# A change to a kernel

A Trainium2 kernel in Tile. Each change is traced through the code before it is run; then its result is given, and at the end why.

## The inputs

From the reference program:

~~~python
kernel_name = 'mk_macaron_d1_jaxref_r4_72aa84'
_drawn_inputs = setup_inputs
def setup_inputs(seed: int=0):
    np.random.seed(seed)
    _w = jnp.asarray
    def _L0_attn_setup():
        import jax, jax.numpy as jnp
        import numpy as np
        B, S, D = (2, 512, 512)
        N_HEADS, N_KV_HEADS = (16, 4)
        HEAD_DIM = D // N_HEADS
        def _apply_rope(xh, positions):
            Dh = xh.shape[-1]
            half = Dh // 2
            freqs = 1.0 / 10000.0 ** (jnp.arange(half, dtype=jnp.float32) / half)
            angles = positions[:, None].astype(jnp.float32) * freqs[None, :]
            cos, sin = (jnp.cos(angles), jnp.sin(angles))
            xp = xh.reshape(*xh.shape[:-1], half, 2)
            x0, x1 = (xp[..., 0], xp[..., 1])
            r0 = x0 * cos - x1 * sin
            r1 = x0 * sin + x1 * cos
            return jnp.stack([r0, r1], axis=-1).reshape(xh.shape)
        key = jax.random.key(seed)
        ks = jax.random.split(key, 5)
        x = jax.random.normal(ks[0], (B, S, D), dtype=jnp.float32)
        W_q = jax.random.normal(ks[1], (D, D), dtype=jnp.float32) * 0.02
        W_k = jax.random.normal(ks[2], (D, N_KV_HEADS * HEAD_DIM), dtype=jnp.float32) * 0.02
        W_v = jax.random.normal(ks[3], (D, N_KV_HEADS * HEAD_DIM), dtype=jnp.float32) * 0.02
        W_o = jax.random.normal(ks[4], (D, D), dtype=jnp.float32) * 0.02
        return {'x': x, 'W_q': W_q, 'W_k': W_k, 'W_v': W_v, 'W_o': W_o}
    _L0_attn_in = _L0_attn_setup()
    def _L0_ffn_setup():
        import jax, jax.numpy as jnp
        import numpy as np
        def _sparsify_2to4(h):
            B, S, I = h.shape
            g = h.reshape(B, S, I // 4, 4)
            a = jnp.abs(g)
            _, idx = jax.lax.top_k(a, 2)
            pos = jnp.arange(4)
            mask = (pos == idx[..., 0:1]) | (pos == idx[..., 1:2])
            return (g * mask.astype(g.dtype)).reshape(B, S, I)
        key = jax.random.key(seed)
        k1, k2, k3, k4 = jax.random.split(key, 4)
        B, S, H, I = (4, 512, 512, 2048)
        x = jax.random.normal(k1, (B, S, H), dtype=jnp.float32)
        w_gate = jax.random.normal(k2, (H, I), dtype=jnp.float32) / np.sqrt(H)
        w_up = jax.random.normal(k3, (H, I), dtype=jnp.float32) / np.sqrt(H)
        w_down = jax.random.normal(k4, (I, H), dtype=jnp.float32) / np.sqrt(I)
        return {'x': x, 'w_gate': w_gate, 'w_up': w_up, 'w_down': w_down}
    _L0_ffn_in = _L0_ffn_setup()
    _d = {'L0_attn_x': _L0_attn_in['x'], 'L0_attn_W_q': _L0_attn_in['W_q'], 'L0_attn_W_k': _L0_attn_in['W_k'], 'L0_attn_W_v': _L0_attn_in['W_v'], 'L0_attn_W_o': _L0_attn_in['W_o'], 'L0_ffn_w_gate': _L0_ffn_in['w_gate'], 'L0_ffn_w_up': _L0_ffn_in['w_up'], 'L0_ffn_w_down': _L0_ffn_in['w_down']}
    _x0 = _d['L0_attn_x']
    _d['L0_attn_x'] = jax.random.normal(jax.random.fold_in(jax.random.key(seed), 1), (8, 512, 512), dtype=_x0.dtype)
    del _x0
    return _d
def setup_inputs(seed=0):
    import zlib
    import numpy as np
    out = dict(_drawn_inputs(seed))
    spreads = {}
    factors = {'L0_attn_W_q': 8.0, 'L0_attn_W_k': 8.0, 'L0_attn_W_v': 5.002, 'L0_attn_W_o': 5.093}
    for name, (base, spread) in spreads.items():
        noise = np.random.default_rng([zlib.crc32(name.encode()), seed]).standard_normal(out[name].shape)
        drawn = base * np.exp(spread * noise) if base else spread * noise
        out[name] = jnp.asarray(drawn.astype(out[name].dtype))
    for name, factor in factors.items():
        out[name] = (out[name] * factor).astype(out[name].dtype)
    return out
~~~

## The kernel

This version passes the check below. Parts that the changes do not touch are left out, as marked.

~~~python
import math
from collections import deque
from contextlib import ExitStack
from functools import partial
import concourse.bass as bass
import concourse.tile as tile
from concourse import mybir
from concourse._compat import with_exitstack
from concourse.masks import make_identity
FP = mybir.dt.float32
BF = mybir.dt.bfloat16
AF = mybir.ActivationFunctionType
ALU = mybir.AluOpType
AX = mybir.AxisListType
PSUM = bass.MemoryType.PSUM
P = 128
N_HEADS, N_KV, HD = 16, 4, 32
EPS = 1e-5
SWAP = [i ^ 1 for i in range(32)]
# ... lines 20 to 32 left out
):
    nc = tc.nc
    B, S, D = x.shape
    ND = D // P
    NT = S // P
    NCH = w_gu.shape[0]
    KV = N_KV * HD
    HALF = S // 2
# ... lines 41 to 43 left out
    xtp = ctx.enter_context(tc.tile_pool(name="xtp", bufs=2))
# ... lines 45 to 48 left out
    cp = ctx.enter_context(tc.tile_pool(name="cp", bufs=2))
# ... lines 50 to 52 left out
    qkvp = ctx.enter_context(tc.tile_pool(name="qkvp", bufs=1))
    pp = ctx.enter_context(tc.tile_pool(name="pp", bufs=2))
    xnp = ctx.enter_context(tc.tile_pool(name="xnp", bufs=4))
# ... lines 56 to 58 left out
    ps_sc = ctx.enter_context(tc.tile_pool(name="ps_sc", bufs=1, space=PSUM))
    ps_acc = ctx.enter_context(tc.tile_pool(name="ps_acc", bufs=1, space=PSUM))
    ctx.enter_context(tc.manual_schedule())
    tokens = []
    for b in range(B):
        between = [dram.tile([S, D], FP, name=f"x{i}_{b}") for i in (1, 2)]
        tokens.append([x[b], *between, out[b]])
    def load_x(b, i):
        xb = xp.tile([P, NT, D], FP, tag="x", name="x")
        for t in range(NT):
            nc.sync.dma_start(out=xb[:, t, :], in_=tokens[b][i][t * P : (t + 1) * P, :])
        return xb
    Q11, Q12, Q22, Q21 = range(4)
    gu_sums = [dram.tile([P, 4, 2, ND // 2, P], FP, name=f"gu_{i}") for i in range(2 * NCH)]
    def load_gu(i, made):
        w = wgp.tile([P, 4, 2, ND // 2, P], FP, tag="w", name="w")
        t = wgp.tile([P, 4, 2, ND // 2, P], FP, tag="t", name="t")
        if made:
# ... lines 77 to 81 left out
        return w, t
    xs = {(0, 0): load_x(0, 0)}
    gu = {(0, 0, 0): load_gu(0, False)}
    ident = const.tile([P, P], FP, name="ident")
    make_identity(nc, ident)
    minus_half = const.tile([P, 1], FP, name="minus_half")
    nc.vector.memset(minus_half, -0.5)
    ones = const.tile([P, P], BF, name="ones")
    nc.vector.memset(ones, 1.0)
    ones32 = const.tile([P, HD], FP, name="ones32")
    nc.vector.memset(ones32, 1.0)
    dummy = const.tile([P, 2], FP, name="dummy")
    nc.vector.memset(dummy, 0.0)
# ... lines 95 to 120 stand in the diff
        def tile(self, shape, dtype, name):
            ensure(self.uses.popleft())
            self.uses.append([])
            return self.pool.tile(shape, dtype, tag=self.tag, name=name)
        def used(self, entry, back=0):
            self.uses[-1 - back].append(entry)
            return entry
    p_slots = Slots(pp, "p", 2)
    w_slots = Slots(work, "w", 2)
    row_slots = Slots(cp, "row", 2)
    corner_slots = Slots(cp, "corner", 2)
    wa_slots = Slots(wap, "wa", 1)
    sc_slots = Slots(ps_sc, "sc", 1)
    acc_slots = Slots(ps_acc, "acc", 1)
    banks = deque([i, [], 0.0] for i in range(3))
# ... lines 136 to 166 stand in the diff
            if xb is None:
                nc.sync.dma_start(out=xn[t], in_=src[t * P : (t + 1) * P, :])
        mv = small.tile([P, NT, 2], FP, tag="mv", name="mv")
        rs = small.tile([P, 4, NT], FP, tag="rs", name="rs")
        def moments(t):
            st = small.tile([P, 6], FP, tag="st", name="st")
            nc.vector.bn_stats(out=st, in_=xn[t] if xb is None else xb[:, t, :])
            nc.vector.bn_aggr(out=mv[:, t, :], in_=st)
        def scales(ts):
            at = slice(ts[0], ts[-1] + 1)
            va, r0, q, nb = (rs[:, i, at] for i in range(4))
            nc.gpsimd.tensor_scalar(va, mv[:, at, 1], EPS, None, ALU.add)
            nc.gpsimd.tensor_tensor(r0, va, minus_half.to_broadcast([P, len(ts)]), ALU.pow)
            for _ in range(2):
                nc.gpsimd.tensor_tensor(q, r0, r0, ALU.mult)
                nc.gpsimd.tensor_tensor(q, q, va, ALU.mult)
                nc.gpsimd.tensor_scalar(q, q, -0.5, 1.5, ALU.mult, ALU.add)
                nc.gpsimd.tensor_tensor(r0, r0, q, ALU.mult)
            nc.gpsimd.tensor_tensor(nb, mv[:, at, 0], r0, ALU.mult)
# ... lines 186 to 221 stand in the diff
            function(AF.Sqrt)
            for t in range(NT + 1):
                if t < NT:
                    moments(t)
                    va = rs[:, 0, t : t + 1]
                    nc.vector.tensor_scalar(va, mv[:, t, 1:2], EPS, None, ALU.add)
                    nc.scalar.activation(va, va, AF.Sqrt)
                if t:
                    i = t - 1
                    nc.vector.reciprocal(rs[:, 1, i : i + 1], rs[:, 0, i : i + 1])
                    nc.vector.tensor_scalar(
                        xn[i], xb[:, i, :], mv[:, i, 0:1], rs[:, 1, i : i + 1], ALU.subtract, ALU.mult
                    )
# ... lines 235 to 289 stand in the diff
                if half == 0:
                    nc.gpsimd.tensor_tensor(sums[:, 2], h11, h12, ALU.add)
                else:
                    nc.gpsimd.tensor_tensor(sums[:, 1], h21, h22, ALU.add)
                    nc.gpsimd.tensor_tensor(sums[:, 0], h11, h22, ALU.add)
                    nc.gpsimd.tensor_tensor(h12, h12, h22, ALU.subtract)
                    nc.gpsimd.tensor_tensor(h21, h21, h11, ALU.subtract)
            thin["halves"] = half + 1
    def step():
        us, ready = thin["next"]
        thin["next"] = next(thin["steps"], None)
        takes("dve", us, ready)
    def need(halves):
        while thin["halves"] < halves and thin["next"]:
            step()
    def begin(steps):
        while thin["next"]:
            step()
        thin["steps"] = steps
        thin["next"] = next(steps)
# ... lines 310 to 312 left out
    PRODUCTS = (
        ("11", "12-22", ((0, 1, 1), (1, 1, 1))),
        ("11+12", "22", ((0, 0, -1), (0, 1, 1))),
        ("22", "21-11", ((0, 0, 1), (1, 0, 1))),
        ("21+22", "11", ((1, 0, 1), (1, 1, -1))),
        ("11+22", "11+22", ((0, 0, 1), (1, 1, 1))),
        ("12-22", "21+22", ((0, 0, 1),)),
        ("21-11", "11+12", ((1, 1, 1),)),
    )
    SUMS = ("11+22", "12-22", "21-11", "11+12", "21+22")
    combined = {
        (g, name): dram.tile([P, 4, HD2], FP, name=f"wd_{g}_{i}")
        for g in range(NCH // 2)
        for i, name in enumerate(SUMS)
    }
    def combine_down():
# ... lines 329 to 336 stand in the diff
                op = ALU.add if name[2] == "+" else ALU.subtract
# ... lines 338 to 346 stand in the diff
        if (g, name) in combined:
            nc.sync.dma_start(out=w, in_=combined[g, name])
        else:
            i = int(name[0]) - 1
            for q in range(2):
                nc.sync.dma_start(
                    out=w[:, 2 * q : 2 * q + 2, :], in_=w_down[2 * g + q][:, i::2, i * HD2 : (i + 1) * HD2]
                )
# ... lines 355 to 360 stand in the diff
                nc.sync.dma_start(out=done[t * P : (t + 1) * P, :], in_=xb[:, t, :])
        def products(hs, g):
            operands = []
            def load():
                if len(operands) < len(PRODUCTS):
                    operands.append(down_weights(g, PRODUCTS[len(operands)][1]))
            def product(i):
                name, _, quarters = PRODUCTS[i]
                y = Bank([P, 2, HD2], "y")
                for t in range(2):
                    for n in range(4):
                        h, e = hs[n // 2]
                        if name in ("11+22", "21+22", "11+12"):
                            part = e[:, ("11+22", "21+22", "11+12").index(name), n % 2, :]
                        else:
                            row, col = int(name[0]) - 1, int(name[1]) - 1
                            part = h[:, 2 * (n % 2) + col, row * HALF : (row + 1) * HALF]
                        nc.tensor.matmul(
                            out=y.tile[:, t, :],
                            lhsT=part[:, t * P : (t + 1) * P],
                            rhs=operands[i][:, n, :],
# ... lines 382 to 388 stand in the diff
                    to = xb[:, 2 * half : 2 * half + 2, side * HD2 : (side + 1) * HD2]
                    nc.vector.scalar_tensor_tensor(to, y.tile, 0.5 * sign, to, ALU.mult, ALU.add)
# ... lines 391 to 397 stand in the diff
            return [(1 if i < 2 else 2, partial(product, i)) for i in range(len(PRODUCTS))]
        def down(h, w, c, t):
            xb = xs[b, final]
            y = Bank([P, D], "y")
            for r in range(4):
# ... lines 403 to 412 stand in the diff
            n = cols.stop - cols.start
            for m in range(2):
                ps = Bank([P, n], "gu")
                for k in range(ND):
                    q = ((Q11, Q12), (Q21, Q22))[r % 2][k // 2]
# ... lines 418 to 437 stand in the diff
                            out=bank.tile[:, m, :],
                            lhsT=lhs[:, m, k, :],
                            rhs=rhs[:, k, :],
                            start=(first and m == 0 and k == 0),
# ... lines 442 to 452 stand in the diff
            x = Bank([P, 2, HALF], "x")
# ... lines 454 to 460 stand in the diff
            yield 0.5
            product(x, sums[:, 1], ts[:, 1], False, end)
            end = at_right = copied(right, x.tile)
            yield 0.5
            product(v, sums[:, 3], b22, False, at_corner)
            v.free(end=add(right, v, at_right))
            yield 0.5
# ... lines 468 to 476 stand in the diff
            at_left = add(left, z, 0.0)
            z.free(end=at_left)
# ... lines 479 to 491 stand in the diff
                nc.vector.tensor_tensor(t[:, j], a, b, op)
# ... lines 493 to 499 stand in the diff
                    (2, w[:, Q11], w[:, Q21], ALU.subtract),
                    (3, w[:, Q12], t[:, 1], ALU.subtract),
                )
            ]
        opens = (b, final) == blocks[0]
        hs, last_one = [], []
        for c in range(NCH):
            plain = last and c >= NCH - 2
            h = hp.tile([P, 4, S], FP, tag="h", name="h")
            if plain:
                w_plain = p_slots.tile([P, 4, D], FP, "w_plain")
                nc.sync.dma_start(out=w_plain, in_=w_down[c])
                e = None
# ... lines 513 to 521 left out
            if last and c == NCH - 1:
                ws = [gu.pop((b, final, 2 * c))[0], load_gu(2 * c + 1, False)[0]]
# ... lines 524 to 529 left out
            else:
                for pair in range(2):
                    i = 2 * c + pair
                    w, sums = gu.pop((b, final, i))
                    ready = gu_made.pop(i, ())
                    following = after(b, final, i)
                    nb, nf, ni = following
                    same = (nb, nf) == (b, final)
                    if not (last and ni == 2 * NCH - 1):
                        gu[following] = load_gu(ni, not (opens and same or last and ni >= 2 * NCH - 2))
                    if opens and i == 0:
                        gu_made[0] = combine_gu(0, w, sums)
                        groups = (g for r in range(2) for g in hidden(h, w, r, slice(0, S)))
                        last_one = gu_made.pop(0)
                    else:
                        groups = woven(h, w, sums, 2 * pair, ready, last_one)
                    for k, g in enumerate(groups):
                        yield g
                        if k == 3 and opens and same:
# ... lines 549 to 554 stand in the diff
            if c == 0 and (b, final) not in xs:
                for entries in written.values():
                    ensure(entries)
                xs[b, final] = load_x(b, 2 if final else 0)
            hs.append((h, e))
            if plain:
                owed.extend((1 + t // 2, partial(down, h, w_plain, c, t)) for t in range(NT))
            elif c % 2:
                owed.extend(products(hs[-2:], c // 2))
    heads = [slice(kv * HD, (kv + 1) * HD) for kv in range(N_KV)]
    def attention(b):
        ensure(written[b, 0])
        wa = wa_slots.tile([P, ND, D + 2 * KV], FP, "wqkv")
        for src, col in ((w_k, D), (w_q, 0), (w_v, D + KV)):
            nc.sync.dma_start(
                out=wa[:, :, col : col + src.shape[1]], in_=src.rearrange("(c p) n -> p c n", p=P)
            )
        cs = p_slots.tile([P, 4, S], FP, "cs")
        nc.sync.dma_start(out=cs[:, :2, :], in_=rope.rearrange("a p s -> p a s"))
        got = {}
        yield from layernorm_t(got, "xa", tokens[b][1])
        xT = got["xT"]
        qT = qkvp.tile([P, ND, S], FP, tag="qT", name="qT")
        kT = qkvp.tile([P, S], FP, tag="kT", name="kT")
        v = qkvp.tile([P, NT, KV], FP, tag="v", name="v")
        def projected(dst, col, scale):
            ps = Bank([P, S], "proj")
            for k in range(ND):
# ... lines 583 to 605 stand in the diff
            for k in range(ND):
                nc.tensor.matmul(
                    out=vps.tile[:, t, :],
                    lhsT=xT[:, k, t * P : (t + 1) * P],
                    rhs=wa[:, k, D + KV : D + 2 * KV],
                    start=(k == 0),
                    stop=(k == ND - 1),
# ... lines 613 to 623 stand in the diff
                nc.tensor.matmul(
# ... lines 625 to 647 stand in the diff
            p = p_slots.tile([P, N_KV, S], FP, "p")
            for kv, rows in enumerate(heads):
                nc.tensor.matmul(
                    out=st[:, kv, :], lhsT=kT[rows, t * P : (t + 1) * P], rhs=qT[rows, c, :], start=True, stop=False
                )
# ... lines 653 to 664 stand in the diff
                    out=ops[rows, :], lhsT=v[:, t, rows], rhs=p[:, kv, :], start=(t == 0), stop=(t == NT - 1)
                )
            takes("pe", 1.1)
        def summed(p, before):
# ... lines 669 to 731 stand in the diff
            for k in range(ND):
# ... lines 733 to 755 stand in the diff
            return b, final, i + 1
        return *blocks[blocks.index((b, final)) + 1], 0
    def place(b, i):
        return WIDTH * blocks.index((b, i))
    sides = [(9, 25, 3 * NCH, combine_down)]
    for b, i in blocks[1:]:
        sides.append((place(b, i) - 12, place(b, i) - 2, NORM, partial(layernorm_t, normed[b, i], "xf", tokens[b][2 * i])))
    before = 0
    for b in range(B):
        left = place(B - 1, 1) - 13 - before
        first = max(before, place(b, 0) + WIDTH + 16)
        if first % WIDTH > 17:
            first += WIDTH - first % WIDTH
        last = min(place(b, 1) - 13, max(before + left / (B - b), first + 1.4 * WIDTH))
        assert last - first > ATTENTION * 0.8
        sides.append((first, last, ATTENTION, partial(attention, b)))
        before = last
    sides.sort(key=lambda s: s[0])
# ... lines 774 to 798 stand in the diff
    freqs = np.float32(1.0) / np.float32(10000.0) ** (np.arange(half, dtype=np.float32) / np.float32(half))
    angles = np.arange(seq, dtype=np.float32)[None, :] * np.repeat(freqs, 2)[:, None]
    sign = np.where(np.arange(HD) % 2 == 0, np.float32(-1), np.float32(1))[:, None]
    tables = np.stack([np.cos(angles), sign * np.sin(angles)])
    return np.ascontiguousarray(np.tile(tables, (1, P // HD, 1)).astype(np.float32))
def kernel(**inputs):
    import numpy as np
    import concourse.bacc as bacc
    from concourse.bass_utils import run_bass_kernel_spmd
    def given(name):
        return np.asarray(inputs[name])
    x = given("L0_attn_x")
    B, S, D = x.shape
# ... lines 812 to 815 left out
    gate_up = np.stack([gate_up[:, :, place, half] for place, half in ((0, 0), (0, 1), (1, 1), (1, 0))], axis=3)
    w_down = given("L0_ffn_w_down")
    laid_out = {
# ... lines 819 to 825 left out
        "rope": _rope_tables(S),
# ... lines 827 to 829 left out
    for name, a in laid_out.items():
        a = np.ascontiguousarray(a)
        arrays[f"in_{name}"] = a
        args.append(nc.dram_tensor(f"in_{name}", a.shape, mybir.dt.from_np(a.dtype), kind="ExternalInput").ap())
    args.append(nc.dram_tensor("out_0", (B, S, D), FP, kind="ExternalOutput").ap())
# ... lines 835 to 838 left out
~~~

## The check

Each version is built for the chip and then run in the instruction-level simulator with its race detector on. The run must end, and the outputs must be finite and agree with the reference within bounds. A version can fail by a data race, a semaphore race, a deadlock, NaN or inf, wrong values, a read of memory that it has not written, or a refusal by the build. The simulator fills memory that was never written with NaN and refuses most reads of bytes that still belong to an earlier tile. Tile gives a tile its slot at its first write; tiles of one tag take their slots in the order in which the code first writes them, while other ready work may be reordered; a deadlock over slots is found when the kernel is built.

## Change 1, to the kernel above

~~~diff
--- before.py
+++ after.py
@@ -95,26 +95,35 @@
     z = const.tile([P, NT, N_KV, HD], BF, name="z")
     nc.vector.memset(z, 0.0)
     identb = const.tile([P, P], BF, name="identb")
+    HEARD, TOLD = 0.2, 0.15
     at = {"pe": 0.0, "dve": 0.0, "act": 0.0}
-    put_off = deque()
+    urgent, put_off = deque(), deque()
     def takes(engine, us, ready=0.0):
         at[engine] = max(at[engine], ready) + us
         return at[engine]
+    def pe_heard():
+        return at["pe"] + HEARD
     class Later:
-        def __init__(self, us, does, ready=0.0):
-            self.us, self.does, self.ready, self.end = us, does, ready, None
+        def __init__(self, us, does, ready, queue):
+            self.us, self.does, self.ready, self.queue, self.end = us, does, ready, queue, None
         def run(self):
+            assert self.queue.popleft() is self
             self.does()
             self.end = takes("dve", self.us, self.ready)
-    def later(us, does, ready=None):
-        entry = Later(us, does, at["pe"] if ready is None else ready)
-        put_off.append(entry)
-        return entry
+        def fits(self, slack):
+            return max(at["dve"], self.ready) + self.us <= at["pe"] + slack
+    def later(us, does, ready=None, queue=put_off):
+        queue.append(Later(us, does, pe_heard() if ready is None else ready, queue))
+        return queue[-1]
+    def soon(us, does, ready=None):
+        return later(us, does, ready, urgent)
     def ensure(entries):
         for entry in entries:
             while entry.end is None:
-                put_off.popleft().run()
+                entry.queue[0].run()
         return max((entry.end for entry in entries), default=0.0)
+    def when(entries):
+        return max((math.inf if entry.end is None else entry.end for entry in entries), default=0.0)
     class Slots:
         def __init__(self, pool, tag, bufs):
             self.pool, self.tag, self.uses = pool, tag, deque([[] for _ in range(bufs)])
@@ -136,31 +145,33 @@
     class Bank:
         def __init__(self, shape, name, dtype=FP):
             self.slot = banks.popleft()
-            takes("pe", 0.0, max(self.slot[2], ensure(self.slot[1])))
+            takes("pe", 0.0, max(self.slot[2], ensure(self.slot[1])) + TOLD)
             self.slot[1:] = [], 0.0
             self.tile = ps_mm.tile(shape, dtype, tag=f"mm{self.slot[0]}", name=name)
         def free(self, entries=(), end=0.0):
             self.slot[1:] = list(entries), end
             banks.append(self.slot)
     def copied(dst, src):
-        act, dve = max(at["act"], at["pe"]) + 0.65, max(at["dve"], at["pe"]) + 0.75
-        if act < dve + 0.3:
+        act, dve = max(at["act"], pe_heard()) + 0.6, max(at["dve"], pe_heard()) + 0.62
+        if act < dve + 0.2:
             nc.scalar.copy(dst, src)
-            return takes("act", 0.65, at["pe"])
+            return takes("act", 0.6, pe_heard())
         nc.vector.tensor_copy(dst, src)
-        return takes("dve", 0.75, at["pe"])
+        return takes("dve", 0.62, pe_heard())
     def function(f):
         nc.scalar.activation(dummy[:, 1:2], dummy[:, 0:1], f)
-        takes("act", 1.5)
+        takes("act", 1.4)
     def transposed(parts):
         kind = parts[0].dtype
         tr = Bank([P, 4, P], "tr", kind)
         for c, part in enumerate(parts):
             nc.tensor.transpose(tr.tile[:, c, :], part, ident if kind == FP else identb)
-        takes("pe", 0.6)
+        takes("pe", 0.65 if kind == FP else 0.45)
         return tr
+    def now():
+        return 0.0
+    in_xT = []
     def layernorm_t(got, tag, src=None, xb=None):
-        got["xT"] = xT = xtp.tile([P, ND, S], FP, tag="xT", name="xT")
         xn = []
         for t in range(NT):
             xn.append(xnp.tile([P, D], FP, tag=tag, name="xn"))
@@ -186,36 +197,44 @@
             nc.gpsimd.tensor_scalar(nb, nb, -1.0, None, ALU.mult)
         def normalise(t):
             nc.scalar.activation(xn[t], xn[t], AF.Identity, bias=rs[:, 3, t : t + 1], scale=rs[:, 1, t : t + 1])
-            takes("act", 0.85)
+            takes("act", 0.82)
         def turn(t):
+            if t == 0:
+                assert len(in_xT) < 2
+                in_xT.append(got)
+                got["xT"] = xtp.tile([P, ND, S], FP, tag="xT", name="xT")
+            xT = got["xT"]
             tr = transposed([xn[t][:, c * P : (c + 1) * P] for c in range(ND)])
             nc.scalar.copy(xT[:, :, t * P : (t + 1) * P], tr.tile)
-            tr.free(end=takes("act", 0.65, at["pe"]))
+            tr.free(end=takes("act", 0.6, pe_heard()))
         def sums():
+            xT = got["xT"]
             (b11, b12), (b21, b22) = ([xT[:, 2 * i : 2 * i + 2, j * HALF : (j + 1) * HALF] for j in range(2)] for i in range(2))
             got["sums"] = ts = tp.tile([P, 4, 2, HALF], FP, tag="ts", name="ts")
             got["made"] = [
-                later(0.75, partial(nc.vector.tensor_tensor, ts[:, i], a, b, ALU.subtract), at["act"])
+                later(0.62, partial(nc.vector.tensor_tensor, ts[:, i], a, b, ALU.subtract), at["act"])
                 for i, a, b in ((0, b12, b11), (1, b22, ts[:, 0]), (2, b22, b12), (3, b21, ts[:, 1]))
             ]
         if xb is None:
-            yield
-            yield
-            found = [later(0.95, partial(moments, t)) for t in (0, 1)]
-            yield
-            found += [later(0.95, partial(moments, t)) for t in (2, 3)]
+            yield now
+            yield now
+            found = [soon(0.9, partial(moments, t)) for t in (0, 1)]
+            yield now
+            found += [soon(0.9, partial(moments, t)) for t in (2, 3)]
+            yield partial(when, found[:2])
             ensure(found[:2])
             scales((0, 1))
-            yield
+            yield partial(when, found)
             ensure(found)
             scales((2, 3))
-            yield
+            yield now
             for t in range(NT):
                 normalise(t)
-                yield
+                end = at["act"]
+                yield now if t < NT - 1 else lambda: end if len(in_xT) < 2 else None
             for t in range(NT):
                 turn(t)
-                yield
+                yield now
             if tag == "xf":
                 sums()
         else:
@@ -235,55 +254,57 @@
                     turn(i)
             function(AF.Silu)
             sums()
-    def fill(slack=0.2):
+    def fill(slack=HEARD):
         while True:
             steps = thin["next"]
-            if put_off and max(at["dve"], put_off[0].ready) + put_off[0].us <= at["pe"] + slack:
-                put_off.popleft().run()
-            elif steps and max(at["dve"], steps[1]) + steps[0] <= at["pe"] + slack:
+            for queue in (urgent, put_off):
+                if queue and queue[0].fits(slack):
+                    queue[0].run()
+                    break
+            else:
+                if not steps or max(at["dve"], steps[1]) + steps[0] > at["pe"] + slack:
+                    return
                 step()
-            else:
-                return
     thin = {"steps": iter(()), "next": None, "halves": 2}
     def keep_two_of_four(h, made, sums=None, halves=(0, 1)):
         thin["halves"] = halves[0]
         def magnitudes(half):
             a = sp.tile([P, 4, HALF], FP, tag="a", name="a")
             nc.scalar.activation(a, h[:, :, half * HALF : (half + 1) * HALF], AF.Abs)
-            takes("act", 1.1)
+            takes("act", 1.06, at["dve"])
             return a
         yield 0.0, at["pe"] + 2.0
         ensure(made)
         a = magnitudes(halves[0])
         for half in halves:
             hh = h[:, :, half * HALF : (half + 1) * HALF]
-            yield 0.8, at["act"]
+            yield 0.7, at["act"]
             m = sp.tile([P, 8, HALF], BF, tag="m", name="m")
             g01, g23, g02, g13, g03, g12, s0, s1 = (m[:, i, :] for i in range(8))
             nc.vector.tensor_tensor(m[:, 0:2, :], a[:, 0:4:2, :], a[:, 1:4:2, :], ALU.is_ge)
-            yield 0.9, 0.0
+            yield 0.72, 0.0
             nc.vector.tensor_tensor(m[:, 2:4, :], a[:, 0:2, :], a[:, 2:4, :], ALU.is_ge)
-            yield 0.9, 0.0
+            yield 0.7, 0.0
             nc.vector.tensor_tensor(g03, a[:, 0, :], a[:, 3, :], ALU.is_ge)
             nc.vector.tensor_tensor(g12, a[:, 1, :], a[:, 2, :], ALU.is_ge)
             if half != halves[-1]:
                 a = magnitudes(half + 1)
-            yield 0.5, 0.0
+            yield 0.4, 0.0
             nc.vector.tensor_tensor(s0, g01, g02, ALU.add)
             nc.vector.tensor_tensor(s1, g12, g13, ALU.add)
-            yield 0.5, 0.0
+            yield 0.4, 0.0
             nc.vector.tensor_tensor(s0, s0, g03, ALU.add)
             nc.vector.tensor_tensor(s1, s1, g01, ALU.subtract)
-            yield 0.5, 0.0
+            yield 0.4, 0.0
             nc.vector.tensor_tensor(g02, g02, g12, ALU.add)
             nc.vector.tensor_tensor(g03, g03, g13, ALU.add)
-            yield 0.5, 0.0
+            yield 0.4, 0.0
             nc.vector.tensor_tensor(g02, g23, g02, ALU.subtract)
             nc.vector.tensor_tensor(g03, g03, g23, ALU.add)
             for r, (s, op, n) in enumerate(
                 ((s0, ALU.is_ge, 2.0), (s1, ALU.is_ge, 1.0), (g02, ALU.is_ge, 0.0), (g03, ALU.is_le, 1.0))
             ):
-                yield 0.45, 0.0
+                yield 0.36, 0.0
                 nc.vector.scalar_tensor_tensor(hh[:, r, :], s, n, hh[:, r, :], op, ALU.mult)
             if sums is not None:
                 (h11, h21), (h12, h22) = ([h[:, i::2, :HALF], h[:, i::2, HALF:]] for i in range(2))
@@ -329,8 +350,8 @@
         for c in range(NCH):
             raw = p_slots.tile([P, 4, D], FP, "raw")
             nc.sync.dma_start(out=raw, in_=w_down[c])
-            yield
-            yield
+            yield now
+            yield now
             quarter = {f"{i + 1}{j + 1}": raw[:, i::2, j * HD2 : (j + 1) * HD2] for i in range(2) for j in range(2)}
             sums = wa_slots.tile([P, 6, 2, HD2], FP, "sums")
             def combine(i, name, c=c, quarter=quarter, sums=sums):
@@ -338,9 +359,9 @@
                 nc.vector.tensor_tensor(sums[:, i], quarter[name[:2]], quarter[name[3:]], op)
                 nc.sync.dma_start(out=combined[c // 2, name][:, c % 2 * 2 : c % 2 * 2 + 2, :], in_=sums[:, i])
             for i, name in enumerate(SUMS):
-                made = later(0.95, partial(combine, i, name))
+                made = later(0.7, partial(combine, i, name))
             p_slots.used(wa_slots.used(made))
-            yield
+            yield now
         ensure([made])
     def down_weights(g, name):
         w = wdp.tile([P, 4, HD2], FP, tag="wd", name="wd")
@@ -355,6 +376,7 @@
         return w
     def ffn(b, final, last):
         xT = normed[b, final]["xT"]
+        here = normed[b, final]
         done = tokens[b][3 if final else 1]
         def store(xb, ts):
             for t in ts:
@@ -382,7 +404,7 @@
                             start=(n == 0),
                             stop=(n == 3),
                         )
-                takes("pe", 3.45)
+                takes("pe", 3.69)
                 load()
                 xb = xs[b, final]
                 def add(half, side, sign, ends):
@@ -391,7 +413,7 @@
                     if ends and g == NCH // 2 - 1 and i >= 5:
                         store(xb, (0, 1) if i == 5 else (2, 3))
                 fill()
-                y.free([later(0.75, partial(add, *to, to == quarters[-1])) for to in quarters])
+                y.free([soon(0.62, partial(add, *to, to == quarters[-1])) for to in quarters])
                 written[b, final] = y.slot[1]
             for _ in range(3):
                 load()
@@ -403,10 +425,10 @@
                 nc.tensor.matmul(
                     out=y.tile, lhsT=h[:, r, t * P : (t + 1) * P], rhs=w[:, r, :], start=(r == 0), stop=(r == 3)
                 )
-            takes("pe", 3.45)
+            takes("pe", 3.62)
             fill()
             nc.vector.scalar_tensor_tensor(xb[:, t, :], y.tile, 0.5, xb[:, t, :], ALU.mult, ALU.add)
-            y.free(end=takes("dve", 0.75, at["pe"]))
+            y.free(end=takes("dve", 0.62, pe_heard()))
             if c == NCH - 1:
                 store(xb, (t,))
         def hidden(h, w, r, cols):
@@ -418,20 +440,20 @@
                     nc.tensor.matmul(
                         out=ps.tile, lhsT=w[:, q, m, k % 2, :], rhs=xT[:, k, cols], start=(k == 0), stop=(k == ND - 1)
                     )
-                takes("pe", 3.45 * n / S)
+                takes("pe", 3.62 * n / S)
                 fill()
                 if m == 0:
                     nc.scalar.activation(h[:, r, cols], ps.tile, AF.Silu)
-                    ps.free(end=takes("act", 0.65, at["pe"]))
+                    ps.free(end=takes("act", 0.6, pe_heard()))
                 else:
                     nc.vector.tensor_tensor(h[:, r, cols], h[:, r, cols], ps.tile, ALU.mult)
-                    ps.free(end=takes("dve", 0.75, max(at["pe"], at["act"])))
+                    ps.free(end=takes("dve", 0.62, max(pe_heard(), at["act"])))
                 yield n / S
         def woven(h, w, sums, r, made, last_one):
             ts = normed[b, final]["sums"]
             b11, b21, b22 = xT[:, 0:2, :HALF], xT[:, 2:4, :HALF], xT[:, 2:4, HALF:]
             def product(bank, lhs, rhs, first, ready=0.0):
-                takes("pe", 0.0, ready)
+                takes("pe", 0.0, ready + TOLD)
                 for m in range(2):
                     for k in range(2):
                         nc.tensor.matmul(
@@ -442,11 +464,11 @@
                             stop=(k == 1),
                             skip_group_check=True,
                         )
-                takes("pe", 1.75)
+                takes("pe", 1.83)
                 fill()
             def add(to, bank, ready):
                 nc.vector.tensor_tensor(to, bank.tile, to, ALU.add)
-                return takes("dve", 0.75, max(at["pe"], ready))
+                return takes("dve", 0.62, max(pe_heard(), ready))
             row = row_slots.tile([P, 2, S], FP, "row")
             corner = corner_slots.tile([P, 2, HALF], FP, "corner")
             left, right = row[:, :, :HALF], row[:, :, HALF:]
@@ -454,7 +476,7 @@
             product(x, w[:, Q11], b11, True)
             end = copied(left, x.tile)
             yield 0.5
-            takes("pe", 0.0, ensure(normed[b, final].pop("made", ())))
+            takes("pe", 0.0, ensure(normed[b, final].pop("made", ())) + TOLD)
             v = Bank([P, 2, HALF], "v")
             product(v, sums[:, 0], ts[:, 0], True, ensure(made))
             at_corner = copied(corner, v.tile)
@@ -468,9 +490,9 @@
             product(x, sums[:, 2], ts[:, 2], False, end)
             end = add(corner, x, at_corner)
             nc.scalar.activation(h[:, r + 1, HALF:], corner[:, 0, :], AF.Silu)
-            takes("act", 0.45, end)
+            takes("act", 0.4, end)
             multiply = partial(nc.vector.tensor_tensor, h[:, r + 1, HALF:], h[:, r + 1, HALF:], corner[:, 1, :], ALU.mult)
-            corner_slots.used(later(0.45, multiply, at["act"]))
+            corner_slots.used(later(0.36, multiply, at["act"]))
             yield 0.5
             z = Bank([P, 2, HALF], "z")
             product(z, w[:, Q12], b21, True)
@@ -479,13 +501,13 @@
             yield 0.5
             product(x, w[:, Q22], ts[:, 3], False, end)
             nc.scalar.activation(h[:, r + 1, :HALF], x.tile[:, 0, :], AF.Silu)
-            takes("act", 0.45, at["pe"])
+            takes("act", 0.38, pe_heard())
             multiply = partial(nc.vector.tensor_tensor, h[:, r + 1, :HALF], h[:, r + 1, :HALF], x.tile[:, 1, :], ALU.mult)
-            x.free([later(0.45, multiply, at["act"])])
+            x.free([soon(0.36, multiply, at["act"])])
             nc.scalar.activation(h[:, r, :], row[:, 0, :], AF.Silu)
-            takes("act", 0.65, at_left)
+            takes("act", 0.62, at_left)
             multiply = partial(nc.vector.tensor_tensor, h[:, r, :], h[:, r, :], row[:, 1, :], ALU.mult)
-            last_one[:] = [row_slots.used(later(0.75, multiply, at["act"]))]
+            last_one[:] = [row_slots.used(later(0.65, multiply, at["act"]))]
             yield 0.5
         def combine_gu(i, w, t):
             def one(j, a, b, op):
@@ -493,7 +515,7 @@
                 if j == 3:
                     nc.sync.dma_start(out=gu_sums[i], in_=t)
             return [
-                later(0.95, partial(one, j, a, b, op))
+                later(0.62, partial(one, j, a, b, op))
                 for j, a, b, op in (
                     (0, w[:, Q21], w[:, Q22], ALU.add),
                     (1, t[:, 0], w[:, Q11], ALU.subtract),
@@ -549,6 +571,8 @@
                             gu_made[ni] = combine_gu(ni, *gu[following])
                         if pair == 1 and c % 2 == 0 and k in (3, 4):
                             yield from some(1)
+                    if i == 2 * NCH - 1:
+                        in_xT.remove(here)
                     if pair == 1:
                         begin(keep_two_of_four(h, list(last_one), e))
                         yield from some(5, False)
@@ -583,23 +607,23 @@
                 nc.tensor.matmul(
                     out=ps.tile, lhsT=wa[:, k, col : col + P], rhs=xT[:, k, :], start=(k == 0), stop=(k == ND - 1)
                 )
-            takes("pe", 3.45)
+            takes("pe", 3.62)
             fill()
             sw = w_slots.tile([P, S], FP, "sw")
-            later(0.8, partial(nc.vector.stream_shuffle, sw, ps.tile, SWAP))
-            read = later(
-                0.75, partial(nc.vector.scalar_tensor_tensor, dst, ps.tile, scale, cs[:, 0, :], ALU.mult, ALU.mult)
+            soon(0.65, partial(nc.vector.stream_shuffle, sw, ps.tile, SWAP))
+            read = soon(
+                0.62, partial(nc.vector.scalar_tensor_tensor, dst, ps.tile, scale, cs[:, 0, :], ALU.mult, ALU.mult)
             )
             ps.free([read])
-            later(0.75, partial(nc.vector.scalar_tensor_tensor, sw, sw, scale, cs[:, 1, :], ALU.mult, ALU.mult))
-            made = later(0.75, partial(nc.vector.tensor_tensor, dst, dst, sw, ALU.add))
+            soon(0.65, partial(nc.vector.scalar_tensor_tensor, sw, sw, scale, cs[:, 1, :], ALU.mult, ALU.mult))
+            made = soon(0.65, partial(nc.vector.tensor_tensor, dst, dst, sw, ALU.add))
             return [p_slots.used(w_slots.used(made))]
         of_k = projected(kT, D, 1.0)
-        yield
+        yield now
         of_q = []
         for c in range(ND):
             of_q.append(projected(qT[:, c, :], c * P, 1.0 / math.sqrt(HD)))
-            yield
+            yield now
         ensure(of_q[-1])
         vps = Bank([P, NT, KV], "vps")
         for t in range(NT):
@@ -613,11 +637,12 @@
                 )
         takes("pe", 3.75)
         fill()
+        in_xT.remove(got)
         nc.scalar.copy(v, vps.tile)
-        vps.free(end=takes("act", 0.65, at["pe"]))
+        vps.free(end=takes("act", 0.6, pe_heard()))
         wo = wa_slots.tile([P, ND, D + 2 * KV], FP, "wo")
         nc.sync.dma_start(out=wo[:, :, :D], in_=w_o.rearrange("(c p) n -> p c n", p=P))
-        yield
+        yield partial(when, of_k + of_q[0])
         def scores(c, t, nm):
             sc = sc_slots.tile([P, N_KV, S], FP, "sc")
             for kv, rows in enumerate(heads):
@@ -625,23 +650,24 @@
                     out=sc[:, kv, :], lhsT=qT[rows, c, t * P : (t + 1) * P], rhs=kT[rows, :], start=True, stop=True
                 )
             takes("pe", 1.15)
+            found = []
             for two in (slice(0, 2), slice(2, 4)):
-                found = later(
-                    1.25, partial(nc.vector.tensor_reduce, nm[:, t, two], sc[:, two, :], AX.X, ALU.max, negate=True)
-                )
-            return [sc_slots.used(found)]
+                found.append(soon(
+                    1.14, partial(nc.vector.tensor_reduce, nm[:, t, two], sc[:, two, :], AX.X, ALU.max, negate=True)
+                ))
+            return [sc_slots.used(found[-1])]
         def in_pieces(nm):
             def pieces():
                 nc.vector.tensor_copy(z[:, :, :, 0], nm)
                 for i in (1, 2):
                     nc.vector.tensor_tensor(nm, nm, z[:, :, :, i - 1], ALU.subtract)
                     nc.vector.tensor_copy(z[:, :, :, i], nm)
-            return [later(1.3, pieces)]
+            return [soon(1.15, pieces)]
         def pieces_by_row():
             tr = transposed([z[:, t, :, :].rearrange("p h d -> p (h d)") for t in range(NT)])
             mT = small.tile([P, S], BF, tag="mT", name="mT", bufs=1)
             nc.scalar.copy(mT, tr.tile.rearrange("p t q -> p (t q)"))
-            tr.free(end=takes("act", 0.65, at["pe"]))
+            tr.free(end=takes("act", 0.6, pe_heard()))
             return mT
         def exponentials(c, t, mT):
             st = sc_slots.tile([P, N_KV, S], FP, "st")
@@ -653,12 +679,12 @@
             for kv in range(N_KV):
                 rows = slice(kv * HD, kv * HD + 3)
                 nc.tensor.matmul(out=st[:, kv, :], lhsT=ones[rows, :], rhs=mT[rows, :], start=False, stop=True)
-            takes("pe", 1.6)
+            takes("pe", 1.45)
             function(AF.Exp)
             nc.scalar.activation(p, st, AF.Exp)
-            takes("act", 1.95, at["pe"])
+            end = takes("act", 1.88, pe_heard())
             function(AF.Silu)
-            return p
+            return p, end
         def weighted(t, ops, p):
             for kv, rows in enumerate(heads):
                 nc.tensor.matmul(
@@ -669,63 +695,65 @@
             if before is None:
                 return []
             for two in (slice(0, 2), slice(2, 4)):
-                made = later(1.25, partial(nc.vector.tensor_tensor, p[:, two], p[:, two], before[:, two], ALU.add))
+                made = later(1.17, partial(nc.vector.tensor_tensor, p[:, two], p[:, two], before[:, two], ALU.add))
             return [p_slots.used(p_slots.used(made), 1)]
         def divided(c, ops, p, sums):
             ensure(sums)
             den = Bank([P, S], "den")
             for kv, rows in enumerate(heads):
                 nc.tensor.matmul(out=den.tile[rows, :], lhsT=ones32, rhs=p[:, kv, :], start=True, stop=True)
-            takes("pe", 1.1)
+            takes("pe", 1.6)
             rT = w_slots.tile([P, S], FP, "rT")
             nc.scalar.activation(rT, den.tile, AF.Ln)
-            den.free(end=takes("act", 2.0, at["pe"]))
+            den.free(end=takes("act", 1.9, pe_heard()))
             nc.scalar.activation(rT, rT, AF.Exp, scale=-1.0)
-            takes("act", 2.0)
+            takes("act", 1.95)
             function(AF.Silu)
-            made = later(0.75, partial(nc.vector.tensor_tensor, qT[:, c, :], ops, rT, ALU.mult), at["act"])
+            made = later(0.65, partial(nc.vector.tensor_tensor, qT[:, c, :], ops, rT, ALU.mult), at["act"])
             return [acc_slots.used(w_slots.used(made))]
         def maxima():
             return small.tile([P, NT, N_KV], FP, tag="nm", name="nm")
         nm = maxima()
         ensure(of_k + of_q[0])
         for t in range(NT):
-            scores(0, t, nm)
-            yield
+            found = scores(0, t, nm)
+            yield partial(when, found)
         pieces = in_pieces(nm)
-        yield
-        last = None
+        yield partial(when, pieces)
+        last, end = None, 0.0
         for c in range(ND):
             ensure(pieces)
             mT = pieces_by_row()
+            turned = at["act"]
             nm = maxima()
             p = before = None
-            sums = []
+            found, sums = [], []
             for t in range(NT):
                 if t:
                     if t == 1:
                         ops = acc_slots.tile([P, S], FP, "ops")
                     weighted(t - 1, ops, p)
                 if c + 1 < ND:
-                    scores(c + 1, t, nm)
+                    found = scores(c + 1, t, nm)
                 if t:
                     sums = summed(p, before)
                 elif last is not None:
                     out_of = divided(*last)
-                yield
-                before, p = p, exponentials(c, t, mT)
-                yield
+                yield partial(lambda f, turned: max(when(f), turned), found, turned)
+                before = p
+                p, end = exponentials(c, t, mT)
+                yield partial(lambda end: end, end)
             weighted(NT - 1, ops, p)
             if c + 1 < ND:
                 pieces = in_pieces(nm)
             last = (c, ops, p, summed(p, before))
-            yield
+            yield partial(when, pieces + last[3])
         xts = []
         for t in range(NT):
             xts.append(xnp.tile([P, D], FP, tag="xa", name="xt"))
             nc.sync.dma_start(out=xts[t], in_=tokens[b][1][t * P : (t + 1) * P, :])
         out_of = divided(*last)
-        yield
+        yield partial(when, out_of)
         ensure(out_of)
         for t, xt in enumerate(xts):
             y = Bank([P, D], "y")
@@ -733,23 +761,23 @@
                 nc.tensor.matmul(
                     out=y.tile, lhsT=qT[:, k, t * P : (t + 1) * P], rhs=wo[:, k, :D], start=(k == 0), stop=(k == ND - 1)
                 )
-            takes("pe", 3.45)
+            takes("pe", 3.65)
             fill()
             def add(t=t, xt=xt, y=y):
                 nc.vector.tensor_tensor(xt, y.tile, xt, ALU.add)
                 nc.sync.dma_start(out=tokens[b][2][t * P : (t + 1) * P, :], in_=xt)
-            made = [later(0.75, add)]
+            made = [soon(0.62, add)]
             y.free(made)
             if t == NT - 1:
                 ensure(made)
-            yield
+            yield now
     normed = {(b, i): {} for b in range(B) for i in range(2)}
     blocks = [(0, 0), (1, 0)]
     for b in range(2, B):
         blocks += [(b, 0), (b - 2, 1)]
     blocks += [(B - 2, 1), (B - 1, 1)]
     WIDTH = 7 * NCH + 7 * NCH // 2
-    NORM = 5 + 2 * NT
+    NORM = 6 + 2 * NT
     ATTENTION = NORM + ND + 2 + NT + 1 + ND * (2 * NT + 1) + 1 + NT
     def after(b, final, i):
         if i + 1 < 2 * NCH:
@@ -774,25 +802,34 @@
     for _ in layernorm_t(normed[0, 0], "xf", xb=xs[0, 0]):
         pass
     nc.scalar.copy(identb, ident)
+    LATE = 3.0
     n, running = 6.5, []
+    def go_on(side):
+        side["done"] += 1
+        side["ready"] = next(side["stage"])
+        fill()
+        if side["done"] == side["steps"]:
+            assert next(side["stage"], None) is None
+            running.remove(side)
     for b, i in blocks:
+        while "sums" not in normed[b, i]:
+            go_on(next(side for side in running if side["ready"]() is not None))
         for groups in ffn(b, i, (b, i) == blocks[-1]):
             n += groups
             while sides and sides[0][0] <= n:
                 first, last, steps, stage = sides.pop(0)
-                running.append([first, last, steps, stage(), 0])
+                running.append(
+                    {"first": first, "pace": (last - first) / steps, "steps": steps, "done": 0, "stage": stage(), "ready": now}
+                )
             for side in list(running):
-                if side[4] < side[2] * min(1.0, (n - side[0]) / (side[1] - side[0])):
-                    side[4] += 1
-                    next(side[3])
-                    fill()
-                    if side[4] == side[2]:
-                        assert next(side[3], None) is None
-                        running.remove(side)
+                due = side["first"] + side["pace"] * side["done"]
+                ready = side["ready"]()
+                if n > due and ready is not None and (ready <= at["pe"] + TOLD or n > due + LATE):
+                    go_on(side)
     for halves, y in owed:
         need(halves)
         y()
-    assert not put_off
+    assert not put_off and not urgent
 def _rope_tables(seq):
     import numpy as np
     half = HD // 2
~~~

### Trace

1. Hunks in order.
- Queue hunk: `put_off` is joined by `urgent`. `Later` carries its queue, `ensure` pops only `entry.queue`, and `soon` appends to `urgent`.
- Bank, `copied`, `function` and `transposed`: only time estimates change. The matmul banks still rotate through three tags.
- `layernorm_t`: `xT` is made in `turn(0)` and counted in `in_xT`. `moments` becomes `soon`, the `ts` sums stay `later`, and each yield gives a readiness function.
- `fill` tries the head of `urgent`, then the head of `put_off`, then `step()`. `keep_two_of_four` gets new estimates.
- `combine_down`: estimates and yields. `products`: its adds become `soon`.
- `woven`: the multiply that reads `x.tile` becomes `soon`, while the corner and row multiplies stay `later`. `ffn` removes `here` from `in_xT`.
- Attention: projections, maxima, pieces and final adds become `soon`; `summed` and the division stay `later`. `exponentials` returns `p, end`.
- Driver: sides are dicts, gated by readiness, with a loop that waits for `sums`.

2. What the single queue gave. With one FIFO, `ensure([e])` ran everything queued before `e`. Now `while entry.end is None: entry.queue[0].run()` drains one queue only. Tile orders accesses by the order in which the code issues them, so a deferred vector instruction issued after its reader leaves the reader with the old bytes and raises no race. Every `ensure` therefore has to be matched against what it used to pull in.

3. Moments and scales. `found` holds `soon` entries, `ensure(found[:2])` precedes `scales((0, 1))`, and `mv` has no other deferred writer. Closed by that line.

4. The `ts` sums. All four are in `put_off`, in order. `ensure(normed[b, final].pop("made", ()))` stands before the first product that reads `ts[:, 0]`. `gu_made` entries are also `later`, ensured by `ensure(made)`. Both hold.

5. Projections. The shuffle into `sw`, the product into `dst`, the scaling of `sw` and the final add are all `soon`, so their order holds. `ensure(of_q[-1])` drains `urgent` up to the last one, which covers `kT` as well. The tables in `cs` are held by `p_slots.used(...)`.

6. Scores and pieces. Two `tensor_reduce` entries and then `pieces` are all in `urgent`, so `nm` is complete before it is split. `sc_slots.used(found[-1])` covers both halves by FIFO. `summed` and the division stay in `put_off`; `divided` starts with `ensure(sums)`, and the final `ensure(out_of)` drains the earlier divisions.

7. Product adds. `written[b, final] = y.slot[1]` holds `urgent` entries; ensuring the last product's entries runs the earlier adds to `xb` first. Fine for `load_x` and for the norm that reads the stored tokens.

8. `in_xT`. Two slots, `assert len(in_xT) < 2`. The last `normalise` yields a function that returns None while two are held, so `go_on` is not called. Does `in_xT.remove(got)` compare a wrong dict as equal? A block's dict has `sums` besides `xT` once its norm is finished, while attention's has only `xT`, so lengths differ from then on. The holder is removed after its last matmul is issued, so a new `xT` write comes later in the code than the old readers.

9. `woven` and the sparsifier. At the end of `woven`:
`x.free([soon(0.36, multiply, at["act"])])` for `h[:, r + 1, :HALF]`, in `urgent`;
`last_one[:] = [row_slots.used(later(0.65, multiply, at["act"]))]` for `h[:, r, :]`, in `put_off`.
Then `begin(keep_two_of_four(h, list(last_one), e))`, whose first resumption does `ensure(made)` and `magnitudes(halves[0])`, an Abs over `h[:, :, :HALF]`. For pair 1, r = 2, so row 3 of that half is the one multiplied by the `urgent` entry. `ensure(made)` drains `put_off` through the row multiply (the corner multiply is ahead of it) but does not touch `urgent`. Before the change the x multiply stood ahead of the row multiply in the same FIFO and was always run.

10. Does the bank rule close it? The x entry is also forced when its bank is taken again. With the deque [A, B, C]: x takes A, v takes B and frees it (C, B), z takes C and frees it (B, C), x frees A: [B, C, A]. The next `woven` takes B first, C second, A third. So the first product after `begin` does not force it.

11. Can `fill` reach `step()` with the entry still in `urgent`? `begin` stores `(0.0, at["pe"] + 2.0)`. Let pe0 be the PE clock then. At odd c the products owed have mostly been spent by the even c (two single `some(1)` calls and `some(5, False)` cover seven); the body of `some` is left out. The next event is then the next `woven` product, 1.83 long, and its `fill` has limit pe0 + 1.83 + 0.2 = pe0 + 2.03. The step needs max(dve, pe0 + 2.0) ≤ pe0 + 2.03, which holds if the vector clock is not ahead.

12. The x entry needs ready + 0.36 ≤ pe0 + 2.03. With ScalarE idle, ready is about pe0 + 0.58 and it runs first. Suppose `exponentials` ran at the yield just before the last product, ending at PE time Q. ScalarE then stands at least at Q + 0.2 + 1.88 + 1.4 = Q + 3.48. The product moves PE to pe0 = Q + 1.83, and Silu ends at Q + 3.86 = pe0 + 2.03. The entry needs pe0 + 2.39, above the limit, so it does not fit; the row multiply is later still. The loop falls to `step()`: the row multiply is forced, Abs is issued, and the x multiply is still in `urgent`. A `divided` call (1.9 + 1.95 + 1.4) leaves an even longer ScalarE backlog.

13. How often? NCH is 4 if the 2048 hidden columns go 512 to a chunk, so WIDTH = 28 + 14 = 42. An attention has 66 steps at about one per group, with 16 exponentials and 4 divisions, and attentions cover most of the 16 blocks. There are about 32 odd-c ends. A coincidence at a given end is perhaps one in ten, so a few over the run are likely, though the exact clocks depend on left-out lines. A long `urgent` head (1.14) blocking the short entry while a zero-cost step fits is a second route.

14. Effect. Abs sees silu(gate) of row 3 without the factor `up`. The masks for those groups compare unlike quantities, so wrong pairs of four are kept. The later multiply still lands on `h`, so everything stays finite. Tile orders the accesses as issued, so no race is reported.

15. Weighing. No slot cycle, space growth or illegal operand appeared. The lost order between the x multiply and the magnitudes is a real hole, met when ScalarE lags PE near a chunk end, which the schedule makes likely. The forecast is finite, wrong values; a pass remains possible if the clocks never line up or the affected part stays under the bounds.

Verdict before the run: it gives wrong values (chance of passing: 36 in 100).

### Result

The version deadlocked.

~~~text
DeadlockException: Deadlock detected!
Tile xn_5286 (needed by I-5287, InstDMACopy from kernel.py::179) is waiting for a slot of tag 'xa' of pool 'xnp' (bufs=4); all of that tag's slots are held by xn_5282, xn_5284, xt_5215, xt_5217.
If the tiles on a line above must be live at the same time, raise bufs= for their tag or give some of them another tag.
  line 872, in kernel: with tile.TileContext(nc) as tc:
~~~

## Trying a fix

The message says that `xn_5286`, a load in `layernorm_t`, finds the four `xa` slots held by `xn_5282`, `xn_5284`, `xt_5215` and `xt_5217`. Only attention uses `xa`; its last step runs `ensure(made)`, so held `xt` tiles mean that a second attention began before the first ended. The remaining stores follow the new loads on the sync queue, likely closing the cycle. The new driver line with `ready <= at["pe"] + TOLD or n > due + LATE` lets steps lag by 3.0 groups, yet `first` may equal the previous `last`. The same lag threatens `layernorm_t` on `tokens[b][2]`: with NCH likely 4, attention 0 ends at 113 and that norm starts at 114. Starts must follow completed attentions; gating the first `ready` serves both and keeps the pacing.

~~~diff
--- before.py
+++ after.py
@@ -172,4 +172,7 @@
         return 0.0
     in_xT = []
+    attended = []
+    def follows(count):
+        return lambda: None if len(attended) < count else 0.0
     def layernorm_t(got, tag, src=None, xb=None):
         xn = []
@@ -771,4 +774,5 @@
             if t == NT - 1:
                 ensure(made)
+                attended.append(b)
             yield now
     normed = {(b, i): {} for b in range(B) for i in range(2)}
@@ -786,7 +790,9 @@
     def place(b, i):
         return WIDTH * blocks.index((b, i))
-    sides = [(9, 25, 3 * NCH, combine_down)]
+    sides = [(9, 25, 3 * NCH, combine_down, 0)]
     for b, i in blocks[1:]:
-        sides.append((place(b, i) - 12, place(b, i) - 2, NORM, partial(layernorm_t, normed[b, i], "xf", tokens[b][2 * i])))
+        sides.append(
+            (place(b, i) - 12, place(b, i) - 2, NORM, partial(layernorm_t, normed[b, i], "xf", tokens[b][2 * i]), (b + 1) * i)
+        )
     before = 0
     for b in range(B):
@@ -797,5 +803,5 @@
         last = min(place(b, 1) - 13, max(before + left / (B - b), first + 1.4 * WIDTH))
         assert last - first > ATTENTION * 0.8
-        sides.append((first, last, ATTENTION, partial(attention, b)))
+        sides.append((first, last, ATTENTION, partial(attention, b), b))
         before = last
     sides.sort(key=lambda s: s[0])
@@ -818,7 +824,14 @@
             n += groups
             while sides and sides[0][0] <= n:
-                first, last, steps, stage = sides.pop(0)
+                first, last, steps, stage, needed = sides.pop(0)
                 running.append(
-                    {"first": first, "pace": (last - first) / steps, "steps": steps, "done": 0, "stage": stage(), "ready": now}
+                    {
+                        "first": first,
+                        "pace": (last - first) / steps,
+                        "steps": steps,
+                        "done": 0,
+                        "stage": stage(),
+                        "ready": follows(needed),
+                    }
                 )
             for side in list(running):
~~~

No attention can now load `xa` tiles before the earlier one has issued its last store, and no norm of `tokens[b][2]` can load before attention `b` has written it. A waiting norm stays in `running`, so the loop on `sums` finishes the attention and then the norm. The two-slot `in_xT` count meets a shifted order. The order hole of step 9, between the urgent multiply and Abs, remains and could give wrong values; a pass is still somewhat likelier. Chance of passing: 66 in 100.

The patched version gave wrong values.

~~~text
output 0 (8, 512, 512): relative error 3.861e-02 (under 2e-2 is asked for); farthest at (3, 125, 203): -0.8592121005058289 for 2.1383965015411377
~~~

### A second try, on top of the first

The run shows the slot fault gone and another that it hid: the build now completes, and output 0 is finite with relative error 3.861e-02 against 2e-2. The deciding order is that of steps 9 to 12. `x.free([soon(0.36, multiply, at["act"])])` puts the multiply of `h[:, r + 1, :HALF]` in `urgent`, while `last_one[:]` keeps only the row entry of `put_off`. `ensure(made)` in `keep_two_of_four` therefore no longer pulls in the former, and the bank rotation does not force it soon enough. When ScalarE lags, Abs reads a row without its factor and wrong pairs are kept. Naming both entries in `last_one` restores the order and leaves the multiply urgent. The corner multiply needs nothing: it stands ahead of the row multiply in one queue.

~~~diff
--- before.py
+++ after.py
@@ -507,9 +507,10 @@
             takes("act", 0.38, pe_heard())
             multiply = partial(nc.vector.tensor_tensor, h[:, r + 1, :HALF], h[:, r + 1, :HALF], x.tile[:, 1, :], ALU.mult)
-            x.free([soon(0.36, multiply, at["act"])])
+            halved = soon(0.36, multiply, at["act"])
+            x.free([halved])
             nc.scalar.activation(h[:, r, :], row[:, 0, :], AF.Silu)
             takes("act", 0.62, at_left)
             multiply = partial(nc.vector.tensor_tensor, h[:, r, :], h[:, r, :], row[:, 1, :], ALU.mult)
-            last_one[:] = [row_slots.used(later(0.65, multiply, at["act"]))]
+            last_one[:] = [halved, row_slots.used(later(0.65, multiply, at["act"]))]
             yield 0.5
         def combine_gu(i, w, t):
~~~

`ensure(made)` now runs both multiplies before `magnitudes`, so Abs reads finished rows whatever the clocks say. Draining `urgent` up to that entry only issues work whose inputs are already issued, and no tile is added. The other pairs that cross the two queues are each closed by an `ensure` or a slot. The remaining risk is another lost order on left-out lines or a schedule shifted by the forced entries; a pass is likely. Chance of passing: 87 in 100.

The patched version passed the check.

The run confirms that with both multiplies in `last_one`, on top of the first try's gates, the check passes; the patched version was not run on a chip. Both faults are cured, and the multiply stays in `urgent`. Ruled out is the overlap of one attention's tail with the next one's loads, which is the overlap that the build refused. The gate on the norm of `tokens[b][2]` was not tested alone. That all other pairs across the queues are closed rests partly on left-out lines.

## Why change 1 failed

The rule that decides the deadlock is the stated one on slots, together with `tc.manual_schedule()`: a tile takes its slot at its first write, and here the work that frees the slot stands later in the code, on a sync queue that is kept in the order written. Before the change, the driver's quota, without a readiness gate, aimed to reach every step by `last`, and only that kept attentions apart. With NCH = 4, attention 1 ends and attention 2 starts at 185, with no gap.

The second fault falls under another rule: an access that the code issues after its reader cannot give that reader its value. Before the change one queue supplied the order, since draining it up to the row multiply also ran the multiply ahead of it. With two queues, the last entry that a reader depends on in each queue has to be named in its `ensure` or forced by some other line ahead of the reader.

On a chip. The build stops while the instructions are being ordered, so no program exists and nothing reaches a chip.

The trace in hindsight. Steps 9 to 12 found the lost order that the first try's run then bore out as wrong values, and adding the entry to `last_one` cured it. Which clocks met in that run is not shown, and the odds in step 13, "one in ten", were a guess.

What was missed came first, in the build. Step 15 says "No slot cycle, space growth or illegal operand appeared", but no step examined tag `xa` or the start rule in the driver. Step 13 computed WIDTH 42 and 66 steps, then stopped before working out the `sides`. A few more lines of arithmetic, set beside `n > due + LATE` and `xnp` with `bufs=4`, show that an overlap is possible. Step 8 checked the two `xT` slots and not `xnp`, another pool that attentions share.

To carry over. When a change lets staged work slip behind its schedule, compute the start and end of neighbouring stages that share a pool tag, and check that something other than the schedule keeps the next one from allocating before the earlier one's last release is issued. When it splits one queue in two, check that each reader's last needed entry in either queue is still forced before the reader is issued.
